# A change to a kernel

A Trainium2 kernel in raw Bass. Each change is traced through the code before it is run; then its result is given, and at the end why.

## The inputs

The reference program's inputs, by name, type and shape:

~~~text
x: float32 [4, 512, 512]
ctx_1024: float32 [4, 512, 256]
L0_xattn_Wq: float32 [512, 512]
L0_xattn_bq: float32 [512]
L0_xattn_Wk: float32 [256, 512]
L0_xattn_bk: float32 [512]
L0_xattn_Wv: float32 [256, 512]
L0_xattn_bv: float32 [512]
L0_xattn_Wkv_dca: float32 [256, 1024]
L0_xattn_bkv_dca: float32 [1024]
L0_xattn_qn_w: float32 [32]
L0_xattn_qn_b: float32 [32]
L0_xattn_kn_w: float32 [32]
L0_xattn_kn_b: float32 [32]
L0_xattn_kn_dca_w: float32 [32]
L0_xattn_kn_dca_b: float32 [32]
L0_xattn_Wo: float32 [512, 512]
L0_xattn_bo: float32 [512]
L0_ffn_Wr: float32 [512, 7]
L0_ffn_br: float32 [7]
L0_ffn_gate_bias: float32 [7]
L0_ffn_Wup: float32 [7, 512, 512]
L0_ffn_bup: float32 [7, 512]
L0_ffn_Wgate: float32 [7, 512, 512]
L0_ffn_bgate: float32 [7, 512]
L0_ffn_Wdown: float32 [7, 512, 512]
L0_ffn_bdown: float32 [7, 512]
L0_ffn_Wsu: float32 [512, 512]
L0_ffn_bsu: float32 [512]
L0_ffn_Wsg: float32 [512, 512]
L0_ffn_bsg: float32 [512]
L0_ffn_Wsd: float32 [512, 512]
L0_ffn_bsd: float32 [512]
~~~

## The kernel

This version passes the check below. Parts that the changes do not touch are left out, as marked.

~~~python
from contextlib import ExitStack
import numpy as np
import concourse.bass as bass
from concourse import mybir
F32 = mybir.dt.float32
F16 = mybir.dt.float16
BF16 = mybir.dt.bfloat16
I32 = mybir.dt.int32
U32 = mybir.dt.uint32
ALU = mybir.AluOpType
ACT = mybir.ActivationFunctionType
AX = mybir.AxisListType
ds = bass.ds
P = 128
B = 4
S = 512
D = 512
C = 256
H = 16
HD = D // H
NDCA = 16
NMAIN = S - NDCA
TB = S // P
NT = B * TB
KD = D // P
KC = C // P
CH = D // P
E = 7
NM = 3
TOP = 2
NBLK = (B * S * TOP + E * (P - 1)) // P
# ... lines 32 to 34 left out
WS = 16.0
# ... lines 36 to 38 left out
VSEG = 5
PAIR = 2
UNROLL = 4
E_EARLY = 2
# ... lines 43 to 48 stand in the diff
        return
    eng.wait_ge(sem, value)
class Map:
# ... lines 52 to 59 left out
def build(nc, t, out, upto=99, dbg=None):
    ctx = ExitStack()
    mine = []
    def sem(name):
        mine.append(nc.alloc_semaphore(name=name))
        return mine[-1]
# ... lines 66 to 71 left out
    with ctx:
# ... lines 73 to 80 left out
        w_exp = nc.alloc_sbuf_tensor_at("w_exp", [P, 2 * E, NM, 2, KD // 2, D], F16, offset=SBUF_LO)
        late_sb = Map(nc, SBUF_LO + 2 * PER_E, SBUF_LO + 3 * PER_E)
        xT_late = late_sb("xT_late", [P, B // 2, KD, 2, S], F16)
# ... lines 84 to 89 left out
        ident = const("ident", [P, P], F32)
        ident_b = const("ident_b", [P, P], BF16)
        ones = const("ones", [P, 2, HD], F32)
# ... lines 93 to 105 left out
        WO_AT = SBUF_HI - CONST - 2 * KD * D * 2
        wo = nc.alloc_sbuf_tensor_at("wo", [P, 2, KD, D], F16, offset=WO_AT)
        V_AT = (WO_AT - V_BYTES) // 32 * 32
        v_all = nc.alloc_sbuf_tensor_at("v_all", [P, VSEG, B * H, HD], F32, offset=V_AT)
        O_AT = V_AT - O_BYTES
        oT_all = nc.alloc_sbuf_tensor_at("oT_all", [P, B, KD, 2, S], F16, offset=O_AT)
        zero = nc.alloc_sbuf_tensor_at("zero", [P, D], F32, offset=O_AT + (B - 1) * KD * 2 * S * 2)
# ... lines 113 to 118 left out
        q_stk = stk_sb("q_stk", [P, SLOTS, S], F16)
        k_stk = stk_sb("k_stk", [P, SLOTS, S], F16)
        A_RAW_AT = stk_sb.at
        a_raw = nc.alloc_sbuf_tensor_at("a_raw", [P, 2, D], F32, offset=A_RAW_AT)
        late_heads = Map(nc, O_AT + (B - 1) * KD * 2 * S * 2 + 2 * S * 2, O_AT + O_BYTES)
        q_hi = late_heads("q_hi", [P, 2, S], F16)
        k_hi = late_heads("k_hi", [P, 2, S], F16)
        nm = nc.alloc_sbuf_tensor_at("nm", [P, TB, HEAD_GROUP, HD], BF16, offset=O_AT - P * TB * 2)
# ... lines 127 to 129 left out
        qk_stored = [[sem(f"{x}_stored{k}") for k in range(2)] for x in "qk"]
        x0_loaded = sem("x0_loaded")
        bo_loaded = sem("bo_loaded")
# ... lines 133 to 138 stand in the diff
        w_scaled = sem("w_scaled")
        mine.clear()
        def load_half(eng, raw, loaded, k, half, m):
            shared = isinstance(k, int) and k in (0, E + 1)
            src = s_dram[m][:, ds(half * 2, 2), :] if shared else w_dram[m][:, ds((k - 1) * KD + half * 2, 2), :]
            eng.dma_start(raw, src).then_inc(loaded, 16)
        def split_half(pool, raw, loaded, arrived, k, half, m, n, piece):
            x = (k % E if isinstance(k, int) else k) * 2 + half
            hi, lo = (w_exp[:, ds(x, 1), m, y, :, :].rearrange("p o k n -> p (o k n)") for y in range(2))
            w = raw.rearrange("p k n -> p (k n)")
            ws = ws_tile[:, :].broadcast_to([P, KD // 2 * D])
            if piece == 0:
                pool.wait_ge(loaded, 16 * arrived)
                pool.tensor_tensor(hi, w, ws, ALU.mult).then_inc(w_scaled, 1)
            elif piece == 1:
                pool.wait_ge(w_scaled, 2 * n + 1)
                pool.tensor_tensor(seen[:, :], ws_tile[:, :], ws_tile[:, :], ALU.add)
                pool.tensor_scalar(w, w, WS, 0.0, ALU.mult, ALU.add).then_inc(w_scaled, 1)
            else:
                pool.wait_ge(w_scaled, 2 * n + 2)
                pool.tensor_tensor(lo, w, hi, ALU.subtract).then_inc(split_done, 1)
        def scale_half(act, raw, loaded, arrived, k, half, m, n, piece):
            hi = w_exp[:, k % E * 2 + half, m, 0, :, :]
            if piece == 0:
                act.wait_ge(loaded, 16 * arrived)
                act.activation(hi, raw, ACT.Copy, scale=WS).then_inc(w_scaled, 1)
            else:
                act.wait_ge(w_scaled, 2 * n + 1)
                act.activation(raw, raw, ACT.Copy, scale=WS).then_inc(w_scaled, 1)
        plan = dict(locals())
        project(nc, t, sem, plan)
        end_stage()
        if upto > 1:
            attend(nc, t, sem, plan)
        if upto > 2:
# ... lines 174 to 179 left out
def project(nc, t, sem, g_):
    ident, ident_b, ones, v_all, m_main, m_dca, wo = (
        g_[k] for k in ("ident", "ident_b", "ones", "v_all", "m_main", "m_dca", "wo"))
# ... lines 183 to 199 left out
    x_in = sb("x_in", [P, 2, D], F32)
# ... lines 201 to 226 left out
    names = """consts masks sel wq_ld wkv_ld wdca_ld b_loaded a_loaded w_sum b_sum wq_cent w_cent bq_cent b_cent w_16 wq_hi w_hi wq_lo wkv_lo w_lo aff_t aff
        stats aggr veps sd_r rs_r xn_r xT_t cT_t xT_h cT_h xT_l cT_l q_mm k_mm v_mm q_ev k_ev v_ev
        sq_r hv_s hv_r hs_r hr_r qn_r kn_r wo_ld wo_hi wo_16 wo_lo qT_t kT_t qa_r ka_r q_h k_h q_l k_l"""
    s = {n: sem("p_" + n) for n in names.split()}
    x_ld = [sem("p_x_loaded0"), sem("p_x_loaded1")]
    c_ld = [sem("p_c_loaded0"), sem("p_c_loaded1")]
    st_q, st_k = g_["qk_stored"]
    with ExitStack() as ps:
        def bank(name):
            return ps.enter_context(nc.psum_tensor(name, [P, 512], F32))
        psS = ps.enter_context(nc.psum_tensor("p_psS", [P, HEAD_GROUP, 512], F32))
        psX, psC, psQ = (psS[:, n] for n in range(3))
        psK, psV, psQT, psKT = (bank("p_" + n) for n in ("psK", "psV", "psQT", "psKT"))
        block = ps.enter_context(nc.Block())
        def g_of(b, j):
            return b * TB + j
        def load(sp, b, j):
# ... lines 244 to 248 left out
            at_least(sp, s["xn_r"], g - 1)
            sp.dma_start(x_in[:, j % 2], t["x"][b, j * P:(j + 1) * P, :] if isinstance(b, int)
# ... lines 251 to 253 left out
        def store(sp, b, j):
# ... lines 255 to 258 left out
            for buf, dst, hi, lo, done in ((q_st, q_dram, "q_h", "q_l", st_q), (k_st, k_dram, "k_h", "k_l", st_k)):
                sp.wait_ge(s[hi], g + 1)
                sp.wait_ge(s[lo], g + 1)
                for r, part in enumerate((0, 0, 1) if dst is q_dram else (0, 1, 0)):
                    d = dst[r, ds(b * D, D), slot * PAIR * P:(slot + 1) * PAIR * P]
# ... lines 264 to 286 left out
        def _(sp):
# ... lines 288 to 298 left out
            for kv in range(2):
                dst = w_view(bkv[P - NDCA:P, 1, :], True)[:, :, kv, :]
# ... lines 301 to 322 left out
        def _(pool):
# ... lines 324 to 351 left out
            for i in range(2):
# ... lines 353 to 357 left out
                while width:
                    pool.wait_ge(s["b_sum"], 6 * i + k)
                    dst = b_half[:, :, 0:width] if width > 1 else total.unsqueeze(2)
# ... lines 361 to 402 left out
        def _(act):
# ... lines 404 to 430 left out
            def back(b, j):
# ... lines 432 to 434 left out
                for buf, a, p_t, tt, dn, hi, lo, stored, w in (
# ... lines 436 to 441 left out
                    ins = act.activation(a[:, :, 0:m], pt[:, :, 0:m], ACT.Identity,
                                         scale=affine_s[:, w:w + 1], bias=affine_s[:, w + 1:w + 2])
                    if m < P:
                        ins = act.activation(a[:, :, m:P], pt[:, :, m:P], ACT.Identity,
# ... lines 446 to 492 left out
        def _(dve):
# ... lines 494 to 513 left out
                dve.tensor_scalar(ve[:, j % 2], mv[:, j % 2, 1:2], LN_EPS, None, ALU.add).then_inc(s["veps"], 1)
# ... lines 515 to 579 left out
            def early_max(i):
                dve.wait_ge(g_["s_mm"], i + 1)
                psum = psS[:, :, 0:NMAIN], psS[:, :, NMAIN:S]
                nm = g_["nm"][:, i, :, 0:2]
# ... lines 584 to 645 left out
        def _(pe):
            pe.wait_ge(s["masks"], 1)
            def front(b, j):
# ... lines 649 to 651 left out
                for c in range(KD):
                    ins = pe.transpose(psX[:, c * P:(c + 1) * P], xn[:, j % 2, c * P:(c + 1) * P], ident[:, :])
# ... lines 654 to 656 left out
                for c in range(KC):
                    ins = pe.transpose(psC[:, c * P:(c + 1) * P], c_in[:, j % 2, c * P:(c + 1) * P], ident[:, :])
                ins.then_inc(s["cT_t"], 1)
            def product(dst, terms):
                for n, (a, w) in enumerate(terms):
                    ins = pe.matmul(dst, a, w, start=(n == 0), stop=(n == len(terms) - 1))
# ... lines 663 to 665 left out
            def mid(b, j):
# ... lines 667 to 669 left out
                if isinstance(g, int) and g == 0:
                    for c in range(KD):
                        pe.wait_ge(s["wq_lo"], c + 1)
                        for x, y in ((0, 0), (1, 0), (0, 1)):
                            ins = pe.matmul(psQ, xT[:, 0, x, c, :], wq[:, y, c, :], start=(c + x + y == 0), stop=(c == KD - 1 and y == 1))
# ... lines 675 to 681 left out
                for dst, ev, mm, cols in ((psK, "k_ev", "k_mm", slice(0, D)), (psV, "v_ev", "v_mm", slice(D, 2 * D))):
                    at_least(pe, s[ev], g)
                    if j < TB - 1:
                        terms = passes(cT[:, j % 2], wkv, cols, KC)
                    else:
                        terms = passes(cTm, wkv, cols, KC) + passes(cTd, wdca, cols, KC)
                    product(dst[:, :], terms).then_inc(s[mm], 1)
            def back(b, j):
                g = g_of(b, j)
                for src, dst, rdy, used, dn in ((qn, psQT, "qn_r", "qa_r", "qT_t"), (kn, psKT, "kn_r", "ka_r", "kT_t")):
# ... lines 692 to 695 left out
                    for c in range(CH):
                        ins = pe.transpose(dst[:, c * P:(c + 1) * P], src[:, c * P:(c + 1) * P], ident[:, :])
                    ins.then_inc(s[dn], 1)
            def early_scores(i):
                if i == 0:
                    pe.wait_ge(g_["hi_loaded"][0], 32)
# ... lines 702 to 704 left out
                for h in range(HEAD_GROUP):
                    at = slice(h * HD, (h + 1) * HD)
                    ins = pe.matmul(psS[:, h], g_["q_hi"][at, 0, i * P:(i + 1) * P], g_["k_hi"][at, 0, :], start=True, stop=True, tile_position=(h * HD, 0))
                ins.then_inc(g_["s_mm"], 1)
            def steps(b, first, last):
                for j in range(TB):
# ... lines 711 to 714 left out
                    if first and j == 0:
                        pe.wait_ge(s["a_loaded"], 16 * 6)
                        pe.transpose(psKT[:, 0:6], affine[:, :], ident[0:6, 0:6]).then_inc(s["aff_t"], 1)
# ... lines 718 to 728 left out
            back(B - 1, TB - 1)
            for i in range(1, MAX_EARLY):
# ... lines 731 to 738 stand in the diff
    NG = N // G
    RING = (5, 5, 6, 7)
    SUMS = G + 1
    K3 = 3 * HD
    KR = K3 + 2
    PERIODS = NG + 3
    raw = g_["a_raw"]
# ... lines 746 to 751 left out
    names = """m_mm mrow t_mm exp sum_1 sums_mm d_mm v_mm dca_mm d_seen d_rec rec_main rec_dca o_main o_dca o_sum o_hi o_lo"""
    s = {n: sem("a_" + n) for n in names.split()}
    s["s_mm"], s["max"] = g_["s_mm"], g_["seen_max"]
    raw_ld = sem("a_raw_loaded")
    zeroed = sem("a_zeroed")
    CLEAR_AT = 2 * G
    with ExitStack() as ps:
        psS = ps.enter_context(nc.psum_tensor("a_psS", [P, G, 512], F32))
        psT = ps.enter_context(nc.psum_tensor("a_psT", [P, 2, 512], F32))
        psO = ps.enter_context(nc.psum_tensor("a_psO", [P, 512], F32))
        psX = ps.enter_context(nc.psum_tensor("a_psX", [P, 512], F32))
        block = ps.enter_context(nc.Block())
        def scored(p):
            return 0 <= p < NG
        def probs(n, k):
            return p_t[k][:, n % RING[k], :]
        early = [(m, k, half) for m in range(NM) for k in range(E_EARLY) for half in range(2)]
# ... lines 769 to 772 left out
        def _(sp):
            pair = TB // PAIR - 1
            for buf, dst, done, parts in ((g_["q_st"], q_dram, g_["qk_stored"][0], (0, 0, 1)), (g_["k_st"], k_dram, g_["qk_stored"][1], (0, 1, 0))):
                for r, part in enumerate(parts):
                    d = dst[r, (B - 1) * D:B * D, pair * PAIR * P:(pair + 1) * PAIR * P]
                    sp.dma_start(d.rearrange("(c p) t -> p c t", p=P), buf[:, pair, part]).then_inc(done[pair], 16)
            for u in range(N):
                if u == 2 * G - 1:
# ... lines 781 to 785 left out
                gr = u // G + 1
                if u % G == 0 and 2 <= gr < NG:
                    sp.wait_ge(s["s_mm"], TB * (gr - 1))
                    for stk, dr in ((q_hi, q_dram), (k_hi, k_dram)):
                        sp.dma_start(stk[:, gr % 2, :], dr[0, gr * P:(gr + 1) * P, :]).then_inc(hi_loaded[gr % 2], 16)
# ... lines 791 to 833 left out
                        pool.tensor_tensor(oT_all[:, b, c, 1, :], r_main[:, (p - 3) % 2], oT_all[:, b, c, 0, :], ALU.subtract).then_inc(s["o_lo"], 1)
# ... lines 835 to 881 left out
        def _(dve):
# ... lines 883 to 906 left out
            def scaled_dca(gr):
                dve.wait_ge(s["dca_mm"], gr + 1)
                dve.wait_ge(s["rec_dca"], gr + 1)
                dve.tensor_tensor(r_dca[:, :], psX[:, :], r_dca[:, :], ALU.mult).then_inc(s["o_dca"], 1)
            def scaled_main(gr):
                dve.wait_ge(s["v_mm"], TB * (gr + 1))
                dve.wait_ge(s["rec_main"], gr + 1)
                dve.tensor_tensor(r_main[:, gr % 2], psO[:, :], r_main[:, gr % 2], ALU.mult).then_inc(s["o_main"], 1)
            for p in range(PERIODS):
# ... lines 916 to 924 left out
                if scored(old):
                    inverses(old)
                    scaled_dca(old)
                    main_inverse(old)
# ... lines 929 to 934 stand in the diff
                if i == 0:
                    pe.wait_ge(hi_loaded[p % 2], 32 * (p // 2 + 1))
                at_least(pe, s["max"], TB * p + i)
                for h in range(G):
                    at = slice(h * HD, (h + 1) * HD)
                    ins = pe.matmul(psS[:, h], q_hi[at, p % 2, i * P:(i + 1) * P], k_hi[at, p % 2, :], start=True, stop=True, tile_position=(h * HD, 0))
                ins.then_inc(s["s_mm"], 1)
            def max_rows(gr):
                pe.wait_ge(s["max"], TB * (gr + 1))
                at_least(pe, s["o_dca"], gr - 1)
                for q in range(TB):
                    ins = pe.matmul(psX[:, q * P:(q + 1) * P], nm[:, q, :, :].rearrange("p h o -> p (h o)"), ident_b[:, :], start=True, stop=True)
                ins.then_inc(s["m_mm"], 1)
            def scores_t(w, k):
                if k == 0:
                    pe.wait_ge(loaded[w % SLOTS], 32 * (w // SLOTS + 1))
                    pe.wait_ge(s["mrow"], w + 1)
                at_least(pe, s["exp"], TB * w + k - 1)
                pe.matmul(psT[:, k % 2], k_stk[0:KR, w % SLOTS, k * P:(k + 1) * P], q_stk[0:KR, w % SLOTS, :],
                          start=True, stop=True).then_inc(s["t_mm"], 1)
            def four(dst, stationary, gr, moving, first, last):
                for j in range(G):
                    n = gr * G + j
                    ins = pe.matmul(dst[j * HD:(j + 1) * HD, :], stationary(n), moving(n), start=first, stop=last, tile_position=(0, j * HD))
                return ins
            def sums(gr):
                pe.wait_ge(s["mrow"], min(G * (gr + 2), N))
                pe.wait_ge(s["sum_1"], (gr + 1) * G)
                four(psX, lambda n: ones[:, 0, :], gr, lambda n: p_sum[:, n % SUMS, :], True, False).then_inc(s["sums_mm"], 1)
# ... lines 964 to 981 left out
            for p in range(PERIODS):
# ... lines 983 to 1011 left out
                turned_pair(now, 2, 0)
                if scored(old):
# ... lines 1014 to 1019 stand in the diff
    low = Map(nc, SBUF_LO + E_EARLY * g_["PER_E"], g_["O_AT"])
    xn2 = low("xn2", [P, NT, D], F32)
# ... lines 1022 to 1029 left out
    ones = low("ones_r", [P, P], F32)
# ... lines 1031 to 1034 left out
    lg, bg, eq, cand, prod, member, within, tile_n, scan_a, scan_b, place = (
        low("r_" + n, R, F32) for n in "lg bg eq cand prod member within tile_n scan_a scan_b place".split())
# ... lines 1037 to 1062 left out
    x_in = sb("o_x", [P, 3, D], F32)
    x1 = sb("o_x1", [P, 3, D], F32)
# ... lines 1065 to 1067 left out
    st_seen = sb("o_st_seen", [P, 1], F32)
    mv = sb("o_mv", [P, 2, 2], F32)
    ve = sb("o_ve", [P, 2, 1], F32)
# ... lines 1071 to 1080 stand in the diff
    again_ld = [sem(f"o_x1_again_loaded{k}") for k in range(3)]
    y_st = [sem("o_y_stored0"), sem("o_y_stored1")]
    dve_step = sem("o_dve_step")
    ORDER = (("u", 0), ("u", 1), ("g", 0), ("g", 1), ("d", 0), ("d", 1))
    def over_tiles(x):
        return x.unsqueeze(1).broadcast_to(R)
    def over_experts(x):
        return x.unsqueeze(2).broadcast_to(R)
    with ExitStack() as ps:
        def bank(name):
            return ps.enter_context(nc.psum_tensor(name, [P, 512], F32))
        psY = [bank("o_psY0"), bank("o_psY1")]
        psN = [bank("o_psN0"), bank("o_psN1")]
        psE = [bank("o_psE0"), bank("o_psE1")]
        psR, psW = bank("o_psR"), bank("o_psW")
        ring = psE + psY + psN
        block = ps.enter_context(nc.Block())
        def nth_chunk(kind, grp, c):
            return KD * ORDER.index((kind, grp)) + c
        def chunk_bank(kind, grp, c):
            return ring[nth_chunk(kind, grp, c) % len(ring)]
        @block.sync
        def _(sp):
            x_rows = t["x"].rearrange("b s d -> (b s) d")
            def load(n):
                at_least(sp, s["x1_r"], n - 2)
                sp.dma_start(x_in[:, n % 3], x_rows[n * P:(n + 1) * P, :]).then_inc(x_ld[n % 3], 16)
            load(1)
            load(2)
            sp.dma_start(wr[:, :, :], t["L0_ffn_Wr"].rearrange("(k p) n -> p k n", p=P)).then_inc(s["r_loaded"], 16)
            sp.dma_start(br[:, :], t["L0_ffn_br"].partition_broadcast(P)).then_inc(s["br_loaded"], 16)
            sp.dma_start(gb[:, :], t["L0_ffn_gate_bias"].partition_broadcast(P)).then_inc(s["br_loaded"], 16)
            sp.dma_start(b_up[:, :], t["L0_ffn_bsu"].rearrange("(c p) -> p c", p=P), allow_slow_non_contiguous=True).then_inc(s["col_loaded"], 16)
            sp.dma_start(b_gate[:, :], t["L0_ffn_bsg"].rearrange("(c p) -> p c", p=P), allow_slow_non_contiguous=True).then_inc(s["col_loaded"], 16)
            for n in range(NT + 1):
                if n < NT:
                    sp.wait_ge(s["x1_r"], n + 1)
                    sp.dma_start(g_["x1_dram"][n * P:(n + 1) * P, :], x1[:, n % 3]).then_inc(x1_st[n % 3], 16)
                if n + 3 < NT:
                    load(n + 3)
            def again(m):
                sp.wait_ge(x1_st[m % 3], 16 * (m // 3 + 1))
                at_least(sp, s["d_r"], m - 2)
# ... lines 1124 to 1126 left out
            for b in range(B // 2, B):
                sp.wait_ge(s["xT_l"], TB * (b + 1))
                sp.dma_start(g_["xT_dram"][:, (b - B // 2) * KD * 2 * S:(b - B // 2 + 1) * KD * 2 * S],
                             xT_all[:, b, :, :, :].rearrange("p k x s -> p (k x s)")).then_inc(xT_st[b - B // 2], 16)
            for m in range(NFIRST):
                sp.wait_ge(s["d_r"], m + 1)
# ... lines 1133 to 1137 left out
            for q in xT_st:
                sp.wait_ge(q, 16)
            for q in y_st:
# ... lines 1141 to 1149 stand in the diff
            pool.iota(bidx_i[:, :], pattern=[[1, NBLK]], base=0, channel_multiplier=0).then_inc(s["iota"], 1)
            pool.wait_ge(s["const0"], 1)
            pool.affine_select(out=tri[:, :], in_=tri[:, :], compare_op=ALU.is_ge, fill=0.0, base=-1,
                               pattern=[[1, P]], channel_multiplier=-1).then_inc(s["const1"], 1)
            for n in range(1, NT):
                if n == 1:
                    pool.wait_ge(s["bo_copied"], 1)
                pool.wait_ge(x_ld[n % 3], 16 * (n // 3 + (n % 3 > 0)))
                pool.tensor_tensor(x_in[:, n % 3], x_in[:, n % 3], bo[:, :], ALU.add).then_inc(s["xb_r"], 1)
            pool.wait_ge(g_["xs_zeroed"], 16 * NBLK)
            pool.wait_ge(s["xn_r"], NT)
# ... lines 1161 to 1167 left out
        def _(act):
            act.wait_ge(g_["bo_loaded"], 16)
            act.activation(bo[:, :], g_["a_raw"][:, 1, :], ACT.Copy).then_inc(s["bo_copied"], 1)
            act.activation(sqrt_first[:, :], ident[:, 0:1], ACT.Sqrt)
            def turned(n):
                act.wait_ge(s["nT_t"], n + 1)
                at_least(act, s["r_mm"], n)
                act.activation(nT[:, :, :], psN[n % 2][:, :].rearrange("p (k n) -> p k n", n=P), ACT.Copy).then_inc(s["nT_c"], 1)
                act.activation(xT_all[:, n // TB, :, 0, n % TB * P:(n % TB + 1) * P], psN[n % 2][:, :].rearrange("p (k n) -> p k n", n=P),
# ... lines 1177 to 1190 left out
            def gate(grp, c):
                act.wait_ge(s["g_mm"], KD * grp + c + 1)
                at_least(act, s["g_l"], KD * (grp - 1) + c + 1)
                act.activation(g[:, c, :], chunk_bank("g", grp, c)[:, :], ACT.Silu, scale=1.0 / WS, bias=b_gate[:, c:c + 1]).then_inc(s["silu"], 1)
            def gated_hi(grp, c):
                act.wait_ge(s["g_r"], KD * grp + c + 1)
                act.activation(gT[grp][:, c, 0, :], g[:, c, :], ACT.Copy).then_inc(s["g_h"], 1)
            act.wait_ge(s["col_loaded"], 32)
# ... lines 1199 to 1211 left out
        def _(dve):
            n_links = [0]
            def link(ins):
                n_links[0] += 1
                ins.then_inc(dve_step, 1)
                dve.wait_ge(dve_step, n_links[0])
            def norm(n):
                dve.wait_ge(s["sd_r"], n + 1)
                dve.reciprocal(rs[:, n % 2], sd[:, n % 2]).then_inc(s["rs_r"], 1)
                dve.wait_ge(s["rs_r"], n + 1)
                dve.tensor_scalar(xn2[:, n, :], x1[:, n % 3], mv[:, n % 2, 0:1], rs[:, n % 2],
# ... lines 1223 to 1231 stand in the diff
                dve.tensor_copy(st_seen[:, :], st[:, n % 2, 0:1])
                dve.bn_aggr(mv[:, n % 2], st[:, n % 2]).then_inc(s["aggr"], 1)
                dve.wait_ge(s["aggr"], n + 1)
                dve.tensor_scalar(ve[:, n % 2], mv[:, n % 2, 1:2], LN_EPS, None, ALU.add).then_inc(s["veps"], 1)
            def turned_low(n):
                dve.wait_ge(s["xT_h"], n + 1)
                at = slice(n % TB * P, (n % TB + 1) * P)
                dve.tensor_tensor(xT_all[:, n // TB, :, 1, at], psN[n % 2][:, :].rearrange("p (k n) -> p k n", n=P),
                                  xT_all[:, n // TB, :, 0, at], ALU.subtract).then_inc(s["xT_l"], 1)
            for n in range(NT + 2):
                if n == TB:
# ... lines 1243 to 1245 left out
                    dve.wait_ge(s["bo_copied"], 1)
# ... lines 1247 to 1252 left out
            def up_low(grp, c):
                dve.wait_ge(s["u_h"], KD * grp + c + 1)
                dve.tensor_tensor(uT[grp][:, c, 1, :], u[grp][:, c, :], uT[grp][:, c, 0, :], ALU.subtract).then_inc(s["u_l"], 1)
            def gated(grp, c):
                dve.wait_ge(s["silu"], KD * grp + c + 1)
                dve.tensor_tensor(g[:, c, :], g[:, c, :], u[grp][:, c, :], ALU.mult).then_inc(s["g_r"], 1)
            def gated_low(grp, c):
                dve.wait_ge(s["g_h"], KD * grp + c + 1)
                dve.tensor_tensor(gT[grp][:, c, 1, :], g[:, c, :], gT[grp][:, c, 0, :], ALU.subtract).then_inc(s["g_l"], 1)
# ... lines 1262 to 1300 left out
            src, dst = tile_n, scan_a
            step = 1
            while step < NT:
                link(dve.tensor_copy(dst[:, 0:step, :], src[:, 0:step, :]))
                link(dve.tensor_tensor(dst[:, step:NT, :], src[:, step:NT, :], src[:, 0:NT - step, :], ALU.add))
                src, dst = dst, (scan_b if dst is scan_a else scan_a)
# ... lines 1307 to 1365 left out
        def _(pe):
            def turn(n):
# ... lines 1368 to 1370 left out
                for c in range(KD):
                    ins = pe.transpose(psN[n % 2][:, c * P:(c + 1) * P], xn2[:, n, c * P:(c + 1) * P], ident[:, :])
                ins.then_inc(s["nT_t"], 1)
            def attended(n):
                b, j = divmod(n, TB)
                at_least(pe, s["x1_r"], n - 1)
                terms = [(q, x, y) for q in range(KD) for x, y in ((0, 0), (1, 0), (0, 1))]
                for i, (q, x, y) in enumerate(terms):
                    ins = pe.matmul(psY[n % 2][:, :], oT_all[:, b, q, x, j * P:(j + 1) * P], wo[:, y, q, :],
                                    start=(i == 0), stop=(i == len(terms) - 1))
                ins.then_inc(s["y_mm"], 1)
            def scores(n):
# ... lines 1383 to 1385 left out
                for q in range(KD):
                    ins = pe.matmul(psR[:, n * (E + 1):n * (E + 1) + E], nT[:, q, :], wr[:, q, :], start=(q == 0), stop=(q == KD - 1))
                ins.then_inc(s["r_mm"], 1)
            def free(kind, grp, c):
# ... lines 1390 to 1397 left out
                elif q >= 2:
                    pe.wait_ge(s["x1_r"], NT)
            def weight(m, y, q):
                return w_exp[:, q // 2, m, y, q % 2, :]
            def product(dst, terms):
                for i, (a, b) in enumerate(terms):
                    ins = pe.matmul(dst[:, :], a, b, start=(i == 0), stop=(i == len(terms) - 1))
                return ins
            def up(grp, c):
                free("u", grp, c)
                pe.wait_ge(s["xT_l"], TB * grp + TB)
                at = slice(c * P, (c + 1) * P)
                product(chunk_bank("u", grp, c), [(weight(0, y, q)[:, at], xT_all[:, grp, q, x, :]) for q in range(KD)
                                                  for x, y in ((0, 0), (1, 0), (0, 1))]).then_inc(s["u_mm"], 1)
            def gate(grp, c):
                free("g", grp, c)
                pe.wait_ge(s["u_l"], KD * grp + KD)
                at = slice(c * P, (c + 1) * P)
                product(chunk_bank("g", grp, c), [(weight(1, y, q)[:, at], uT[grp][:, q, x, :]) for q in range(KD)
                                                  for x, y in ((0, 0), (1, 0), (0, 1))]).then_inc(s["g_mm"], 1)
            def down(grp, j):
                free("d", grp, j)
                pe.wait_ge(s["g_l"], KD * grp + KD)
                at = slice(j * P, (j + 1) * P)
                product(chunk_bank("d", grp, j), [(gT[grp][:, q, x, at], weight(2, y, q)) for q in range(KD)
                                                  for x, y in ((0, 0), (1, 0), (0, 1))]).then_inc(s["d_mm"], 1)
            def prefix():
                pe.wait_ge(s["const1"], 2)
                pe.wait_ge(s["member"], 1)
                m = member[:, :, :].rearrange("p n e -> p (n e)")
# ... lines 1428 to 1437 stand in the diff
            up(0, 0)
            scores(NT - 2)
            turn(NT - 1)
# ... lines 1441 to 1455 left out
def routed(nc, t, sem, g_):
    w_exp, blk_k, blk_w, ident, seen, ws_tile, bias = (
        g_[k] for k in "w_exp blk_k blk_w ident seen ws_tile bias".split())
    tag = "e_"
    N = NBLK
    sb = Map(nc, SBUF_LO + E * g_["PER_E"], g_["AUX_AT"])
    x_in = sb(tag + "x", [P, 2, D], F32)
# ... lines 1463 to 1468 left out
    raw = sb("e_raw", [P, 2, 2, D], F32)
    names = "xT_t xT_h xT_l u_mm u_r uT_t uT_h uT_l g_mm g_in silu g_r gT_t gT_h gT_l y_mm y_r b_up b_gate"
    s = {n: sem(tag + n) for n in names.split()}
    x_ld = [sem(tag + "x_loaded0"), sem(tag + "x_loaded1")]
    raw_ld = [sem("e_raw_loaded0"), sem("e_raw_loaded1")]
    late_ld = sem("e_late_loaded")
    y_st = [sem(tag + "y_stored0"), sem(tag + "y_stored1")]
    def live(n, lag):
        return not isinstance(n, int) or 0 <= n - lag < N
    def run(eng, step):
        peeled = 4
        left = (N - 2 - peeled) % UNROLL
        for n in range(peeled):
            step(n, n % 2, n // 2)
        if N - 2 - peeled >= UNROLL:
            with eng.Fori(0, (N - 2 - peeled) // UNROLL) as r:
                for q in range(UNROLL):
                    step(r * UNROLL + peeled + q, q % 2, r * (UNROLL // 2) + (peeled + q) // 2)
        for n in range(N - 2 - left, N - 2):
            step(n, n % 2, n // 2)
        for n in range(N - 2, N + 2):
            step(n, n % 2, n // 2)
    with ExitStack() as ps:
        def bank(name):
            return ps.enter_context(nc.psum_tensor(tag + name, [P, 512], F32))
        psX, psU, psUT, psG, psGT, psY = (bank(n) for n in ("psX", "psU", "psUT", "psG", "psGT", "psY"))
        block = ps.enter_context(nc.Block())
        @block.sync
        def _(sp):
            def rows(name, n):
                return g_[name][ds(n * P, P), :]
            def load(n, j):
                at_least(sp, s["xT_t"], n - 1)
                sp.dma_start(x_in[:, j], rows("xs_dram", n)).then_inc(x_ld[j], 16)
            def biases(n):
                k = sp.value_load(blk_k[0:1, ds(n, 1)], min_val=1, max_val=E)
                for m, (name, done, used) in enumerate((("L0_ffn_bup", "b_up", "u_r"), ("L0_ffn_bgate", "b_gate", "g_in"))):
                    at_least(sp, s[used], n)
                    sp.dma_start(bias[:, m, :], t[name][ds(k - 1, 1), :].rearrange("o n -> (o n)").partition_broadcast(P)).then_inc(s[done], 16)
            def step(n, j, i):
                if not isinstance(n, int) or n + 2 < N:
# ... lines 1510 to 1515 left out
                if isinstance(n, int) and n == N - 2:
                    sp.wait_ge(s["y_mm"], 2 * (B * S // P))
                    sp.dma_start(g_["xT_late"][:, :, :, :, :].rearrange("p b k x s -> p (b k x s)"), g_["xT_dram"]).then_inc(late_ld, 16)
                    sp.dma_start(g_["of_first"][:, :, :], g_["x1_dram"][0:NBASE * P, :].rearrange("(n p) d -> p n d", p=P)).then_inc(late_ld, 16)
# ... lines 1520 to 1523 left out
            for q in y_st:
                sp.wait_ge(q, 8 * N)
            sp.wait_ge(late_ld, 32)
# ... lines 1527 to 1604 left out
                    dve.tensor_tensor(g[:, :], g[:, :], u[:, j], ALU.mult).then_inc(s["g_r"], 1)
# ... lines 1606 to 1608 left out
        def _(pe):
            def transposes(dst, src, done):
                for c in range(KD):
                    ins = pe.transpose(dst[:, c * P:(c + 1) * P], src[:, c * P:(c + 1) * P], ident[:, :])
                ins.then_inc(done, 1)
            def product(dst, a, w, m, chunks=range(KD)):
                terms = []
# ... lines 1616 to 1618 left out
                for k, (stationary, moving) in enumerate(terms):
                    ins = pe.matmul(dst[:, :], stationary, moving, start=(k == 0 and chunks[0] == 0),
# ... lines 1621 to 1626 left out
            def step(n, j, i):
                if live(n, 0):
                    k, w = turn(n), place(n)
                    pe.wait_ge(g_["split_done"], k * (2 * NM) + 2 * NM + 1)
                    pe.wait_ge(s["xT_l"], n + 1)
                    at_least(pe, s["u_r"], n)
                    product(psU, xT[:, j], w, 0).then_inc(s["u_mm"], 1)
                if live(n, 2):
# ... lines 1635 to 1637 left out
                    product(psY, gT[:, j], w2, 2, range(0, KD // 2))
                if live(n, 1):
                    pe.wait_ge(s["g_r"], n)
                    at_least(pe, s["gT_l"], n - 1)
                    transposes(psGT, g, s["gT_t"])
                if live(n, 0):
                    pe.wait_ge(s["u_r"], n + 1)
                    at_least(pe, s["uT_l"], n)
                    transposes(psUT, u[:, j], s["uT_t"])
                if live(n, 2):
                    product(psY, gT[:, j], w2, 2, range(KD // 2, KD)).then_inc(s["y_mm"], 1)
                if live(n, -1):
                    pe.wait_ge(x_ld[(j + 1) % 2], (i + 1 if j == 0 else i + 2) * 16)
                    at_least(pe, s["xT_l"], n + 1)
                    transposes(psX, x_in[:, (j + 1) % 2], s["xT_t"])
                if live(n, 0):
                    pe.wait_ge(s["uT_l"], n + 1)
                    at_least(pe, s["g_in"], n)
# ... lines 1656 to 1661 stand in the diff
    GRP = (NT - NFIRST) // TB
    K3 = 3 * (E + 1)
    low = Map(nc, SBUF_LO, SBUF_LO + g_["PER_E"])
# ... lines 1665 to 1672 left out
    bd_raw = sb("bd_raw", [K3, D], F32)
    bd_16 = sb("bd_16", [K3, D], F32)
    bd_hi = sb("bd_hi", [K3, D], F16)
# ... lines 1676 to 1684 stand in the diff
    def yr(m, k):
        return yr0[:, m, k, :] if m < 6 else yr1[:, m - 6, k, :]
    def row(m):
        return of[:, m, :] if m < NBASE else of_more[:, m - NBASE, :]
    with ExitStack() as ps:
        def bank(name):
            return ps.enter_context(nc.psum_tensor("l_" + name, [P, 512], F32))
        ring = [bank(f"ps{k}") for k in range(6)]
        psP = [bank("psP0"), bank("psP1")]
        block = ps.enter_context(nc.Block())
        def nth_chunk(kind, grp, c):
            return KD * ORDER.index((kind, grp)) + c
        def chunk_bank(kind, grp, c):
            return ring[nth_chunk(kind, grp, c) % len(ring)]
# ... lines 1699 to 1701 left out
        def _(sp):
# ... lines 1703 to 1706 left out
            def store(m):
                if m < NFIRST:
                    sp.wait_ge(s["p_r"], m + 1)
                else:
                    sp.wait_ge(s["d_r"], m - NFIRST + 1)
# ... lines 1712 to 1778 left out
                dve.tensor_tensor(uT[:, grp, c, 1, :], u[:, grp, c, :], uT[:, grp, c, 0, :], ALU.subtract).then_inc(s["u_l"], 1)
            def gated(grp, c):
                dve.wait_ge(s["silu"], KD * grp + c + 1)
                dve.tensor_tensor(g[:, c, :], g[:, c, :], u[:, grp, c, :], ALU.mult).then_inc(s["g_r"], 1)
            def gated_low(grp, c):
                dve.wait_ge(s["g_h"], KD * grp + c + 1)
                dve.tensor_tensor(gT[:, grp, c, 1, :], g[:, c, :], gT[:, grp, c, 0, :], ALU.subtract).then_inc(s["g_l"], 1)
# ... lines 1786 to 1831 left out
        def _(pe):
# ... lines 1833 to 1839 left out
            def product(dst, terms):
                for i, (a, b) in enumerate(terms):
                    ins = pe.matmul(dst[:, :], a, b, start=(i == 0), stop=(i == len(terms) - 1))
                return ins
            def up(grp, c):
                free("u", grp, c)
                at = slice(c * P, (c + 1) * P)
                product(chunk_bank("u", grp, c), [(weight(0, y, q)[:, at], xT[:, grp, q, x, :]) for q in range(KD)
                                                  for x, y in ((0, 0), (1, 0), (0, 1))]).then_inc(s["u_mm"], 1)
            def gate(grp, c):
                free("g", grp, c)
                pe.wait_ge(s["u_l"], KD * grp + KD)
                at = slice(c * P, (c + 1) * P)
                product(chunk_bank("g", grp, c), [(weight(1, y, q)[:, at], uT[:, grp, q, x, :]) for q in range(KD)
                                                  for x, y in ((0, 0), (1, 0), (0, 1))]).then_inc(s["g_mm"], 1)
            def down(grp, j):
                free("d", grp, j)
                pe.wait_ge(s["g_l"], KD * grp + KD)
                at = slice(j * P, (j + 1) * P)
                product(chunk_bank("d", grp, j), [(pT[:, NFIRST + TB * grp + j, :], bd[:, :])] + [
                    (gT[:, grp, q, x, at], weight(2, y, q)) for q in range(KD)
                    for x, y in ((0, 0), (1, 0), (0, 1))]).then_inc(s["d_mm"], 1)
            def turn_probs(q):
                at_least(pe, s["pT_c"], q - 1)
                for c in range(4):
                    ins = pe.transpose(psP[q % 2][0:K3, c * P:(c + 1) * P], pmat[:, 4 * q + c, :, :].rearrange("p a e -> p (a e)"), ident[:, :])
                ins.then_inc(s["pT_t"], 1)
            def first_bias(m):
                if m == 0:
                    pe.wait_ge(s["pT_c"], NT // 4)
                    pe.wait_ge(s["bd1"], 1)
# ... lines 1871 to 1877 stand in the diff
            up(1, 0)
            up(1, 1)
            turn_probs(2)
# ... lines 1881 to 1908 left out
~~~

## The check

Each version is built for the chip and then run in the instruction-level simulator with its race detector on. The run must end, and the outputs must be finite and agree with the reference within bounds. A version can fail by a data race, a semaphore race, a deadlock, NaN or inf, wrong values, a read of memory that it has not written, or a refusal by the build. The simulator fills memory that was never written with NaN and refuses most reads of bytes that still belong to an earlier tile.

## Change 1, to the kernel above

~~~diff
--- before.py
+++ after.py
@@ -43,6 +43,8 @@
 HEAD_GROUP = 4
 SLOTS = HEAD_GROUP
 MAX_EARLY = 2
+UP_EARLY = 2
+Y_EARLY = 2
 SBUF_LO, SBUF_HI = 16512, 229344
 def at_least(eng, sem, value):
     if isinstance(value, int) and value <= 0:
@@ -133,6 +135,8 @@
         stk_loaded = [sem(f"stack_loaded{n}") for n in range(SLOTS)]
         hi_loaded = [sem(f"hi_loaded{n}") for n in range(2)]
         s_mm = sem("a_s_mm")
+        late_u_mm = sem("l_u_mm")
+        y_mm = sem("o_y_mm")
         seen_max = sem("a_max")
         xs_zeroed = sem("xs_zeroed")
         split_done = sem("w_split_done")
@@ -731,8 +735,8 @@
                 early_scores(i)
 SCALE = float(HD) ** -0.5
 def attend(nc, t, sem, g_):
-    ident, ident_b, ones, v_all, oT_all, q_stk, k_stk, q_hi, k_hi, nm, zero, loaded, hi_loaded = (
-        g_[k] for k in "ident ident_b ones v_all oT_all q_stk k_stk q_hi k_hi nm zero stk_loaded hi_loaded".split())
+    ident, ident_b, ones, v_all, oT_all, wo, q_stk, k_stk, q_hi, k_hi, nm, zero, loaded, hi_loaded = (
+        g_[k] for k in "ident ident_b ones v_all oT_all wo q_stk k_stk q_hi k_hi nm zero stk_loaded hi_loaded".split())
     q_dram, k_dram = g_["q_dram"], g_["k_dram"]
     N = B * H
     G = HEAD_GROUP
@@ -929,6 +933,9 @@
                     scaled_main(old)
                 if scored(p + 1):
                     maxima(p + 1, 0)
+            dve.wait_ge(g_["x0_loaded"], 16)
+            dve.wait_ge(g_["bo_loaded"], 16)
+            dve.tensor_tensor(raw[:, 0, :], raw[:, 0, :], raw[:, 1, :], ALU.add)
         @block.tensor
         def _(pe):
             def scores(p, i):
@@ -1014,6 +1021,14 @@
                     values(old, 3)
                 turned_pair(now, 2, 1)
                 turned_pair(now, 3, 0)
+            pe.wait_ge(s["max"], TB * NG)
+            pe.wait_ge(s["o_lo"], KD)
+            for n in range(Y_EARLY):
+                terms = [(q, x, y) for q in range(KD) for x, y in ((0, 0), (1, 0), (0, 1))]
+                for i, (q, x, y) in enumerate(terms):
+                    ins = pe.matmul(psS[:, n], oT_all[:, 0, q, x, n * P:(n + 1) * P], wo[:, y, q, :],
+                                    start=(i == 0), stop=(i == len(terms) - 1))
+                ins.then_inc(g_["y_mm"], 1)
 def output(nc, t, sem, g_):
     w_exp, ident, oT_all, wo, slot, prob, pmat, blk_k, blk_w, b_up, b_gate = (
         g_[k] for k in "w_exp ident oT_all wo slot prob pmat blk_k blk_w b_up b_gate".split())
@@ -1071,10 +1086,11 @@
     sd = sb("o_sd", [P, 2, 1], F32)
     rs = sb("o_rs", [P, 2, 1], F32)
     sqrt_first = sb("sqrt_first", [P, 1], F32)
-    names = """r_loaded bo_copied br_loaded col_loaded xb_r y_mm x1_r stats aggr veps sd_r rs_r xn_r nT_t nT_c r_mm logit
+    names = """r_loaded bo_copied br_loaded col_loaded xb_r x1_r stats aggr veps sd_r rs_r xn_r nT_t nT_c r_mm logit
         xT_h xT_l u_mm u_r u_h u_l g_mm silu g_r g_h g_l d_mm d_r
         const0 const1 iota member prefix exp_in exp slots probs scattered"""
     s = {n: sem("o_" + n) for n in names.split()}
+    s["y_mm"] = g_["y_mm"]
     x_ld = [sem(f"o_x_loaded{k}") for k in range(3)]
     x1_st = [sem(f"o_x1_stored{k}") for k in range(3)]
     xT_st = [sem("o_xT_stored0"), sem("o_xT_stored1")]
@@ -1141,9 +1157,6 @@
                 sp.wait_ge(q, 8 * NFIRST)
         @block.gpsimd
         def _(pool):
-            pool.wait_ge(g_["x0_loaded"], 16)
-            pool.wait_ge(g_["bo_loaded"], 16)
-            pool.tensor_tensor(x_in[:, 0], g_["a_raw"][:, 0, :], g_["a_raw"][:, 1, :], ALU.add).then_inc(s["xb_r"], 1)
             pool.memset(tri[:, :], 1.0).then_inc(s["const0"], 1)
             pool.memset(ones[:, :], 1.0).then_inc(s["const1"], 1)
             pool.iota(ramp_i[:, :], pattern=[[-1, E]], base=E, channel_multiplier=0).then_inc(s["iota"], 1)
@@ -1223,9 +1236,10 @@
                                   ALU.subtract, ALU.mult).then_inc(s["xn_r"], 1)
             def residual(n):
                 dve.wait_ge(s["y_mm"], n + 1)
-                dve.wait_ge(s["xb_r"], n + 1)
+                at_least(dve, s["xb_r"], n)
                 at_least(dve, x1_st[n % 3], 16 * (n // 3))
-                dve.scalar_tensor_tensor(x1[:, n % 3], psY[n % 2][:, :], 1.0 / WS, x_in[:, n % 3], ALU.mult, ALU.add).then_inc(s["x1_r"], 1)
+                dve.scalar_tensor_tensor(x1[:, n % 3], psY[n % 2][:, :], 1.0 / WS, x_in[:, n % 3] if n else g_["a_raw"][:, 0, :],
+                                         ALU.mult, ALU.add).then_inc(s["x1_r"], 1)
                 dve.wait_ge(s["x1_r"], n + 1)
                 dve.bn_stats(st[:, n % 2], x1[:, n % 3]).then_inc(s["stats"], 1)
                 dve.wait_ge(s["stats"], n + 1)
@@ -1428,10 +1442,9 @@
                 pe.matmul(psW[:, 0:NT * E], tri[:, :], m, start=True, stop=True)
                 pe.matmul(psW[:, NT * E:2 * NT * E], ones[:, :], m, start=True, stop=True).then_inc(s["prefix"], 1)
             for n in range(NT):
-                if n >= 2:
+                if n >= Y_EARLY:
                     turn(n - 2)
-                attended(n)
-                if n >= 2:
+                    attended(n)
                     scores(n - 2)
             turn(NT - 2)
             pe.wait_ge(g_["split_done"], 2 * NM * E_EARLY + 1)
@@ -1656,6 +1669,16 @@
                     product(psG, uT, w, 1).then_inc(s["g_mm"], 1)
             step(-1, 1, -1)
             run(pe, step)
+            pe.wait_ge(late_ld, 32)
+            pe.wait_ge(g_["split_done"], (E + 1) * (2 * NM) + 2 * NM + 1)
+            pe.wait_ge(s["xT_l"], N)
+            pe.wait_ge(s["u_r"], N)
+            for c, dst in enumerate((psX, psU)[:UP_EARLY]):
+                terms = [(q, x, y) for q in range(KD) for x, y in ((0, 0), (1, 0), (0, 1))]
+                for i, (q, x, y) in enumerate(terms):
+                    ins = pe.matmul(dst[:, :], w_exp[:, 2 + q // 2, 0, y, q % 2, c * P:(c + 1) * P], g_["xT_late"][:, 0, q, x, :],
+                                    start=(i == 0), stop=(i == len(terms) - 1))
+                ins.then_inc(g_["late_u_mm"], 1)
 def late(nc, t, sem, g_, out):
     w_exp, slot, prob, pmat, ident, xT, of, b_up, b_gate = (
         g_[k] for k in "w_exp slot prob pmat ident xT_late of_first b_up b_gate".split())
@@ -1676,9 +1699,10 @@
     bd = sb("bd", [P, D], F16)
     low3 = sb("low3", [K3, 1], F32)
     pT = sb("pT", [P, NT, P], F16)
-    names = """u_mm u_r u_h u_l g_mm silu g_r g_h g_l d_mm d_r
+    names = """u_r u_h u_l g_mm silu g_r g_h g_l d_mm d_r
         d_loaded low3 zero3 bd0 bd1 pT_t pT_c acc0 acc1 p_mm p_r stored"""
     s = {n: sem("l_" + n) for n in names.split()}
+    s["u_mm"] = g_["late_u_mm"]
     ready = [sem(f"l_gathered{m}") for m in range(NT // 2)]
     base_ld = [sem(f"l_base_loaded{q}") for q in range(NT // NBASE - 1)]
     ORDER = (("u", 0), ("u", 1), ("g", 0), ("g", 1), ("d", 0), ("d", 1))
@@ -1871,7 +1895,7 @@
                 at_least(pe, s["p_r"], m - 1)
                 pe.matmul(psP[m % 2][:, :], pT[:, m, :], bd[:, :], start=True, stop=True).then_inc(s["p_mm"], 1)
             pe.wait_ge(g_["split_done"], (E + 1) * (2 * NM) + 2 * NM + 1)
-            for c in range(KD):
+            for c in range(UP_EARLY, KD):
                 up(0, c)
             turn_probs(0)
             turn_probs(1)
~~~

### Trace

1. The diff in order.
- Constants `UP_EARLY = 2`, `Y_EARLY = 2`.
- `late_u_mm` ("l_u_mm") and `y_mm` ("o_y_mm") join the early semaphores.
- `attend` unpacks `wo`.
- DVE in `attend` adds `raw[:, 1]` into `raw[:, 0]` at its end.
- PE in `attend` runs two attended products into `psS[:, 0:2]`.
- `output` drops its own `y_mm` and takes the shared one.
- Pool in `output` loses two waits, the add into `x_in[:, 0]` and one `xb_r` increment.
- `residual` shifts its `xb_r` count and reads `a_raw[:, 0]` for n = 0.
- The PE loop in `output` skips `attended(0)` and `attended(1)`.
- PE in `routed` gains four waits and two products into psX, psU.
- `late` takes the shared `u_mm` and starts `up(0, c)` at c = 2.

2. Semaphore life. Both new ones are made before `mine.clear()`, beside `split_done` and `bo_loaded`, which already span stages, and before `plan = dict(locals())`. "y_mm" leaves the output names and "u_mm" leaves the late names, so no name is allocated twice. `routed` makes "e_y_mm" and "e_u_mm" in its own dict. The total of live semaphores cannot be formed from the printed lines; growth is at most two in any stage.

3. Which banks hold the early y? In `attend` psS is allocated first with G = 4 banks, so psS is banks 0 to 3, then psT 4 and 5, psO 6, psX 7. In `output` psY[0] and psY[1] are allocated first: banks 0 and 1. `psS[:, n]` for n = 0, 1 is therefore `psY[n % 2]`, provided that scoped PSUM allocation starts again from bank 0. All eight banks are used in both stages, each set in the order of allocation. The data must survive the stage change; nothing printed writes banks 0 or 1 in `output` before `residual`.

4. Is psS free at that point? NG = 64/4 = 16. Scores for (p, i) wait for `max` at 4p + i, so one increment stands for one finished read. `pe.wait_ge(s["max"], TB * NG)` is 64, after the last maxima, the value `max_rows(15)` also waits for. The last score matmuls used four row tiles in separate banks. The Trainium skill's PSUM page warns of different row tiles writing one bank at once; here DVE's read of every score lies between, so those writes have landed.

5. Are the operands of the early y complete? Group g is batch g // 4, chunk g % 4. Pool increments `o_lo` once per group after the subtract that reads the hi part, so `o_lo` >= KD = 4 covers batch 0, hi and lo. Tiles n = 0, 1 use `oT_all[:, 0, q, x, 0:128]` and `[128:256]`. The aliases `zero`, `q_hi`, `k_hi` lie at O_AT + 3*8192 and above, inside batch 3; `nm` lies below O_AT. `wo` is prepared under the project semaphores. The twelve terms have the form of `attended`, with start on the first. F16 operands, 128x128 stationary, 512 columns: one bank, legal.

6. Could this wait hang? `o_lo` reaches 16 by period 18, and PE has issued everything Pool and DVE need before it waits. `max` is DVE's own progress. No cycle.

7. DVE add at the end of `attend`. The old Pool code waited for `x0_loaded` and `bo_loaded` at 16 and computed `a_raw[:, 0] + a_raw[:, 1]`; the same waits now stand before the DVE add. Who issues those loads? The printed start of `output`'s sync queue goes straight to `load(1)`, `load(2)`, and ACT there waits `bo_loaded`; the sync queue that loads tile 0 must be the one in `attend`, in left-out lines. The add is DVE's last instruction, so no earlier consumer is held. It only reads `raw[:, 1]`, so ACT's later copy of `bo` is intact. In-place elementwise with exact overlap has both tensor inputs in SBUF from one start quadrant, legal.

8. The add carries no increment. Is its write seen by `residual(0)`? Between them lies the end of the Block. `output`'s PE reads `oT_all` written by Pool with no printed wait on `o_lo` for the last batches, so the boundary already has to order completion across engines.

9. Does anything overwrite `a_raw[:, 0]` before `residual(0)`? Its life in `output` is now longer. Sync's wr, br, gb, b_up, b_gate loads and the x loads `load(1)` and `load(2)` are unordered with ACT's read of `a_raw[:, 1]` and, before, with Pool's read of `a_raw[:, 0]`, so they cannot lie there. Pool's `tri`, `ones`, `ramp_i`, `bidx_i` used to follow the Pool add without a `bo_copied` wait, and their addresses are not fully printed. This stays a small residue. ACT's nT and xT_all writes depend on `turn(0)`, hence on x1 of tile 0. DVE's work at `n == TB`, which waits for `bo_copied`, comes after `residual(0)` has passed `x1_r` >= 1.

10. `xb_r` counts. Pool increments for n = 1..15, so the value after tile n is n. `residual(0)`: `at_least(.., 0)` makes no wait. `residual(1)`: 1. `residual(15)`: 15, the total. x_in slot 0: `load(3)` waits x1_r >= 1, and Pool for n = 3 waits x_ld[0] >= 16. No printed line waits for 16 increments.

11. `y_mm` counts. PE gives 2 in `attend`; `attended(2)` to `attended(15)` bring 16. `residual(n)` waits n + 1. `attended(2)` waits x1_r >= 1 before bank 0, `attended(3)` x1_r >= 2 before bank 1. The loop at n = 2 issues turn(0), attended(2), scores(0); at n = 15 turn(13), attended(15), scores(13), as before.

12. Routed banks. psX and psU are allocated first: banks 0 and 1. Late `ring[0]`, `ring[1]` come first too, and `chunk_bank("u", 0, c)` is ring[c]. psX's last use is the transpose for block N - 1 = 37, released by `xT_l` >= 38, matching the guard `at_least(pe, s["xT_l"], n + 1)`. psU's last product is block 37, released by `u_r` >= 38. Both totals are N.

13. Operands there. Expert 8 sits in slot 8 % 7 = 1, so half index 2 + q // 2, matrix 0. `split_done` >= 8*6 + 7 = 55 is the value `late` waits for. Can it be reached inside `routed`? The split lines are left out; `raw` and `raw_ld` belong to `routed`, while `late` prints no weight buffer or load semaphore. PE has finished every block by then, so slot 1 is not held by it. `late_ld` >= 32 covers both printed DMAs in full, and the wait right before them is `y_mm` >= 32 of 38. No cycle appears.

14. Layout. `g_["xT_late"][:, 0, q, x, :]` is late's `xT[:, 0, q, x, :]`; the column slice c*P equals `at`. Slot 0 is `low` in `late`; slots 1 and 2 hold the weights and xT, so the operands are disjoint from it. The late consumer waits are not printed, but the sum becomes 2 + c - 1 for c >= 2, unchanged. up(0, 2) and up(0, 3) use banks 2 and 3, leaving 0 and 1 unread-over.

15. Weighing. No certain fault was met. The riskiest new accesses are the PSUM results carried across a stage: banks 0 and 1 for y, closed by `pe.wait_ge(s["max"], TB * NG)` and by psY being allocated first; banks 0 and 1 for late u, closed by the `xT_l` and `u_r` waits at N. What remains is the unseen placement around `a_raw` and the stage end. The forecast is that the version passes.

Verdict before the run: it passes the check (chance of passing: 84 in 100).

### Result

The version read memory that it had not written, or went out of bounds.

~~~text
RuntimeError: Attempt to read data for psum tensor o_psY0 (id: 10) accessed memory that's potentially conflicting with
  - a_psS (line 763, 
~~~

## Why change 1 failed

Another version passed the same check. Against the failing version:

~~~diff
--- before.py
+++ after.py
@@ -169,6 +169,8 @@
             else:
                 act.wait_ge(w_scaled, 2 * n + 1)
                 act.activation(raw, raw, ACT.Copy, scale=WS).then_inc(w_scaled, 1)
+        quad = ctx.enter_context(nc.psum_tensor("quad", [P, HEAD_GROUP, 512], F32))
+        first_banks = [quad[:, n, :] for n in range(HEAD_GROUP)]
         plan = dict(locals())
         project(nc, t, sem, plan)
         end_stage()
@@ -238,7 +240,7 @@
     with ExitStack() as ps:
         def bank(name):
             return ps.enter_context(nc.psum_tensor(name, [P, 512], F32))
-        psS = ps.enter_context(nc.psum_tensor("p_psS", [P, HEAD_GROUP, 512], F32))
+        psS = g_["quad"]
         psX, psC, psQ = (psS[:, n] for n in range(3))
         psK, psV, psQT, psKT = (bank("p_" + n) for n in ("psK", "psV", "psQT", "psKT"))
         block = ps.enter_context(nc.Block())
@@ -760,7 +762,7 @@
     zeroed = sem("a_zeroed")
     CLEAR_AT = 2 * G
     with ExitStack() as ps:
-        psS = ps.enter_context(nc.psum_tensor("a_psS", [P, G, 512], F32))
+        psS = g_["quad"]
         psT = ps.enter_context(nc.psum_tensor("a_psT", [P, 2, 512], F32))
         psO = ps.enter_context(nc.psum_tensor("a_psO", [P, 512], F32))
         psX = ps.enter_context(nc.psum_tensor("a_psX", [P, 512], F32))
@@ -1105,8 +1107,7 @@
     with ExitStack() as ps:
         def bank(name):
             return ps.enter_context(nc.psum_tensor(name, [P, 512], F32))
-        psY = [bank("o_psY0"), bank("o_psY1")]
-        psN = [bank("o_psN0"), bank("o_psN1")]
+        psY, psN = g_["first_banks"][0:2], g_["first_banks"][2:4]
         psE = [bank("o_psE0"), bank("o_psE1")]
         psR, psW = bank("o_psR"), bank("o_psW")
         ring = psE + psY + psN
@@ -1504,7 +1505,8 @@
     with ExitStack() as ps:
         def bank(name):
             return ps.enter_context(nc.psum_tensor(tag + name, [P, 512], F32))
-        psX, psU, psUT, psG, psGT, psY = (bank(n) for n in ("psX", "psU", "psUT", "psG", "psGT", "psY"))
+        psX, psU, psUT, psG = g_["first_banks"]
+        psGT, psY = bank("psGT"), bank("psY")
         block = ps.enter_context(nc.Block())
         @block.sync
         def _(sp):
@@ -1713,7 +1715,7 @@
     with ExitStack() as ps:
         def bank(name):
             return ps.enter_context(nc.psum_tensor("l_" + name, [P, 512], F32))
-        ring = [bank(f"ps{k}") for k in range(6)]
+        ring = g_["first_banks"] + [bank(f"ps{k}") for k in range(2)]
         psP = [bank("psP0"), bank("psP1")]
         block = ps.enter_context(nc.Block())
         def nth_chunk(kind, grp, c):
~~~

The message names a read of `o_psY0` on bytes that `a_psS` may still hold. The change makes PE write tiles 0 and 1 through one tensor, `ins = pe.matmul(psS[:, n], ...)` in `attend`, while `residual(0)` reads through another, `psY[n % 2][:, :]`. `attended(0)` and `attended(1)` are gone, so nothing writes `o_psY0` under its own name before DVE reads it, likely at that first residual. The deciding rule is the check's: most reads of bytes that still belong to an earlier tile are refused, and DVE's read here is one of them. Equal bank order does not transfer ownership.

The change repeats this later: `routed` writes psX and psU, and `late` would read `ring[0]` and `ring[1]`. The run stops before that (not run).

The repair allocates `quad` once in the outer context. `psS = g_["quad"]` in `attend` and `psY, psN = g_["first_banks"][0:2], ...` make writer and reader share one tensor; the `routed` and `late` hunks do the same for the second pair. `project` must use `quad` too, because its own four banks plus four others already fill eight. This cures the ownership fault and fixes the address.

On a chip the failing version would likely be unharmed if psY0 is bank 0: the Trainium skill's PSUM page says nothing resets data within a process. The message shows overlap, not the exact bank.

The trace in hindsight. Step 3 reached the place and closed it wrongly. It reasoned that `psS[:, n]` is `psY[n % 2]` "provided that scoped PSUM allocation starts again from bank 0", then asked only whether anything overwrote the data. It assumed that the same address makes a legal read. The printed code showed two tensors: `nc.psum_tensor("a_psS", [P, G, 512], F32)` inside `attend`'s ExitStack, which ends with the stage, and `bank("o_psY0")` in `output`. The stated check refuses most reads of bytes still owned by an earlier tile, and this is such a read.

Step 12 made the same error for "e_psX" and "e_psU" against "l_ps0" and "l_ps1", and step 15 offered waits and the order of allocation as what closes the risk, although waits order accesses, allocation order gives at most the same address, and neither says anything of ownership.

Steps 8 and 9 left the `a_raw` path partly inferred. The repair does not touch that path and passed the simulator, so it was not this fault. The recounted values hold: NBLK = 38, `split_done` 55, `y_mm` 16, `xb_r` 15.

To carry over. When a change carries a PSUM result from one stage to the next, check that writer and reader use one allocation that stays open across the boundary; matching banks and correct semaphores do not satisfy a checker that tracks which tensor owns the bytes.
